# A change to a kernel

A Trainium2 kernel in raw Bass. Each change is traced through the code before it is run; then its result is given, and at the end why.

## The inputs

From the reference program:

~~~python
kernel_name = 'mk_adaln_ffn_d2_seqx_r8_b5ac9a'
~~~

The reference program's inputs, by name, type and shape:

~~~text
x: float32 [32, 32, 256]
itok_B_0_7: int32 [32]
fside_8xS_0: float32 [8, 32]
itok_B_1_198: int32 [32]
L0_cond_weights: float32 [8, 32, 32]
L0_ffn_w1: float32 [1024, 256]
L0_ffn_b1: float32 [1024]
L0_ffn_w2: float32 [256, 1024]
L0_ffn_b2: float32 [256]
L1_cond_weights: float32 [200, 32, 32]
L1_ffn_wa: float32 [256, 16]
L1_ffn_rg: float32 [16, 256, 128]
L1_ffn_rgb: float32 [16, 128]
L1_ffn_rw1: float32 [16, 256, 128]
L1_ffn_rb1: float32 [16, 128]
L1_ffn_rw2: float32 [16, 128, 256]
L1_ffn_rb2: float32 [16, 256]
L1_ffn_sg: float32 [2, 256, 128]
L1_ffn_sgb: float32 [2, 128]
L1_ffn_sw1: float32 [2, 256, 128]
L1_ffn_sb1: float32 [2, 128]
L1_ffn_sw2: float32 [2, 128, 256]
L1_ffn_sb2: float32 [2, 256]
~~~

## The kernel

This version passes the check below. Parts that the changes do not touch are left out, as marked.

~~~python
import numpy as np
import concourse.bass as bass
from concourse import mybir
from contextlib import ExitStack
P = 128
B, C, D = 32, 32, 256
NT = B * C // P
BT = P // C
KD = D // P
F1 = 1024
KF = F1 // P
E, SH, TOPK = 16, 2, 2
F = 128
N0, N1 = 8, 200
EPS_RMS, EPS_Q, QMAX = 1e-6, 1e-5, 127.0
MAGIC = 1.5 * 2.0 ** 23
NS = (B * C * TOPK + E * (P - 1)) // P
RING = 4
WCOLS = 3 * D
DO = 2 * D
def gate_at(k):
    return 2 * F * k
def up_at(k):
    return 2 * F * k + F
def adaln_moe(nc, x, idx, table0, table1, w1t, b1, w2t, b2, wa, wshared, bshared, wrouted, brouted, bdown, out):
    f32, bf16, i32, u32 = mybir.dt.float32, mybir.dt.bfloat16, mybir.dt.int32, mybir.dt.uint32
    ALU, ACT, AX = mybir.AluOpType, mybir.ActivationFunctionType, mybir.AxisListType
    ctx = ExitStack()
    with ctx:
        def sb(name, shape, dt=f32):
            return ctx.enter_context(nc.sbuf_tensor(name, shape, dt))
        def ps(name, shape, dt=f32):
            return ctx.enter_context(nc.psum_tensor(name, shape, dt))
        def sem(name):
            return ctx.enter_context(nc.semaphore(name))
        def sems(name, n):
            return [sem(f"{name}{i}") for i in range(n)]
        slot_in = nc.dram_tensor("slot_in", [NS * P, D], f32).ap()
        slot_out = nc.dram_tensor("slot_out", [NS * P, D], f32).ap()
        idx_sb = sb("idx_sb", [P, 2, B], i32)
        pidx = sb("pidx", [P, 1], i32)
        cidx = sb("cidx", [P, 1], i32)
        rowidx = sb("rowidx", [P, 2, NT], i32)
        cond0 = sb("cond0", [P, NT, C + 1])
        cond1 = sb("cond1", [P, NT, C])
        blk0 = sb("blk0", [P, NT, P])
        blk1 = sb("blk1", [P, NT, P])
        blkmask = sb("blkmask", [P, BT])
        x_sb = sb("x_sb", [P, NT, D])
        xb_sb = sb("xb_sb", [P, NT, D])
        x1_sb = sb("x1_sb", [P, NT, D])
        y_sb = sb("y_sb", [P, NT, D])
        yT_sb = sb("yT_sb", [P, KD, NT, P])
        raw = sb("raw", [P, 2 * KD * F1])
        w1_sb = raw[:, 0:KD * F1].rearrange("p (k o) -> p k o", k=KD)
        w2_sb = raw[:, KD * F1:].rearrange("p (k o) -> p k o", k=KF)
        brow = raw[:, :].rearrange("p (e n) -> p e n", e=E)
        w1s = sb("w1s", [P, KD, F1], bf16)
# ... lines 59 to 64 left out
        bdown_sb = sb("bdown_sb", [E + SH, D])
        ones_f = sb("ones_f", [P, P])
        ones_b = sb("ones_b", [P, P], bf16)
        before_b = sb("before_b", [P, P], bf16)
        ident_f = sb("ident_f", [P, P])
        ident_b = sb("ident_b", [P, P], bf16)
        zeros = sb("zeros", [P, 1, D])
        h0 = sb("h0", [P, NT, D])
        junk = sb("junk", [P, F1])
        junk0 = sb("junk0", [P, 2, D])
        st = [sb(f"stats{n}", [P, 8, NT]) for n in range(2)]
        halfneg = sb("halfneg", [P, NT])
        arena = sb("arena", [P, (NT + 4) * F1])
# ... lines 78 to 81 left out
        picked = arena[:, 0:NT * TOPK * D].rearrange("p (g n) -> p g n", g=NT)
# ... lines 83 to 88 left out
        topf = sb("topf", [P, NT, TOPK])
# ... lines 90 to 103 left out
        first = sb("first", [P, E])
# ... lines 105 to 109 left out
        slot = sb("slot", [P, NT, TOPK], i32)
        past = sb("past", [P, NS, E])
        texf = sb("texf", [P, NS])
        tex = sb("tex", [P, NS], i32)
        wsh = sb("wsh", [P, SH, WCOLS])
        bsh = sb("bsh", [P, 2, SH])
        shg = sb("shg", [P, 2, 4 * P])
        shy = sb("shy", [P, SH, NT * P])
        base = x1_sb
        xr = x_sb[:, 0:RING, :]
        xrT = sb("xrT", [P, 2, KD, P])
        gub = sb("gub", [P, 2, 2 * F])
        gl = sb("gl", [P, 2, F])
        yr = sb("yr", [P, 2, F])
        yrT = sb("yrT", [P, 2, P])
        bt = sb("bt", [P, RING, 2 * F])
        rr = x_sb[:, RING:2 * RING, :]
        res = h0
        SS, AMAX, VAR, RINV, LIM, INV, SCALE, DEQ = range(8)
        S = [ps(f"S{i}", [P, 512]) for i in range(2)]
        T = [ps(f"T{i}", [P, 512]) for i in range(2)]
        M = [ps(f"M{i}", [P, 1024]) for i in range(2)]
        def T_f(i, n):
            return T[i][:, 0:n * P].rearrange("p (k m) -> p k m", m=P)
        def group(names):
            return (sem(n) for n in names.split())
        d_idx, d_x, d_w1, d_w2, d_b, d_bx, d_wa, d_wsh, d_zero, d_brow = group("d_idx d_x d_w1 d_w2 d_b d_bx d_wa d_wsh d_zero d_brow")
        d_cond0 = sems("d_cond0_", NT)
        d_cond1, d_scatter, d_out = group("d_cond1 d_scatter d_out")
        d_we, d_xr, d_rr = sems("d_we", E), sems("d_xr", RING), sems("d_rr", RING)
        d_pick = sems("d_pick", NT)
        p_const, p_pow, p_blk1, p_xb, p_own, p_bias = group("p_const p_pow p_blk1 p_xb p_own p_bias")
        v_own, v_zero, v_row, v_blk0, v_abs, v_mean, v_h0, v_max0, v_var, v_scale = group(
            "v_own v_zero v_row v_blk0 v_abs v_mean v_h0 v_max0 v_var v_scale")
        v_turned, v_pre, v_max1, v_x1, v_chosen, v_comb, v_slot, v_tex = group(
            "v_turned v_pre v_max1 v_x1 v_chosen v_comb v_slot v_tex")
        v_shy, v_base, v_xrT, v_gub, v_yr, v_res = group("v_shy v_base v_xrT v_gub v_yr v_res")
        a_sign, a_sq0, a_rq0, a_gelu, a_sq1, a_rq1, a_y, a_aff, a_shg, a_gl, a_yrT, a_rr = group(
            "a_sign a_sq0 a_rq0 a_gelu a_sq1 a_rq1 a_y a_aff a_shg a_gl a_yrT a_rr")
        t_mean, t_c0, t_turn, t_mm1, t_mm2, t_c1, t_logit, t_rank, t_tot = group(
            "t_mean t_c0 t_turn t_mm1 t_mm2 t_c1 t_logit t_rank t_tot")
        t_sh, t_base, t_xr, t_gu, t_yr, t_dn = group("t_sh t_base t_xr t_gu t_yr t_dn")
        HALF = NT // 2
        LAG_UP, LAG_GELU, LAG_MAX, LAG_Q1, LAG_TURN, LAG_DOWN, LAG_C1, LAG_YT, LAG_LOGIT = 1, 2, 3, 7, 8, 9, 10, 11, 12
        STEPS = NT + LAG_LOGIT
        def at(i, lag):
            return i - lag if 0 <= i - lag < NT else None
        turns = {}
        for i in range(STEPS):
# ... lines 159 to 165 left out
        def _(sp):
            sp.dma_start(idx_sb[:, :, :], idx.partition_broadcast(P)).then_inc(d_idx, 16)
            sp.dma_start(w1_sb, w1t.rearrange("(k p) o -> p k o", p=P)).then_inc(d_w1, 16)
            sp.wait_ge(d_cond0[HALF - 1], 16)
            sp.dma_start(w2_sb, w2t.rearrange("(k p) o -> p k o", p=P)).then_inc(d_w2, 16)
            sp.dma_start(b1_sb[:, :], b1.partition_broadcast(P)).then_inc(d_b, 16)
            sp.dma_start(wa_sb[:, :, :], wa.rearrange("(k p) e -> p k e", p=P)).then_inc(d_wa, 16)
            sp.dma_start(bdown_sb[:, :], bdown).then_inc(d_wa, 16)
            for e in range(SH):
                sp.dma_start(wsh[:, e, :], wshared[e]).then_inc(d_wsh, 16)
            sp.dma_start(bsh[:, :, :], bshared).then_inc(d_wsh, 16)
            sp.wait_ge(v_zero, 1)
            sp.wait_ge(t_c0, NT)
            sp.dma_start(slot_in.rearrange("(t p) d -> p t d", p=P),
                         zeros[:, :, :].to_broadcast([P, NS, D])).then_inc(d_zero, 16)
            sp.wait_ge(a_sign, 2)
            sp.wait_ge(v_abs, 2)
            sp.dma_start(brow, brouted.partition_broadcast(P)).then_inc(d_brow, 16)
            for e in range(E):
                last = ((e + 1) * WCOLS - 1) // F1
                sp.wait_ge(a_rq1, min(last + 1, NT))
                if last >= NT:
                    sp.wait_ge(a_gelu, NT)
                if last >= NT + 2:
                    sp.wait_ge(t_turn, turns["q1b", NT - 1] + 1)
                sp.dma_start(wres[:, e, :], wrouted[e]).then_inc(d_we[e], 16)
            def load(t, s, n):
                if n:
                    sp.wait_ge(t_xr, t - RING + 1)
                sp.dma_start(xr[:, s, :], slot_in[bass.ds(t * P, P), :]).then_inc(d_xr[s], 16)
            def store(t, s):
                sp.wait_ge(a_rr, t + 1)
                sp.dma_start(slot_out[bass.ds(t * P, P), :], rr[:, s, :]).then_inc(d_rr[s], 16)
            sp.wait_ge(d_scatter, 16 * NT * TOPK)
            for t in range(RING):
                load(t, t, 0)
            for i in range(NS + 3):
                if i + RING < NS:
                    load(i + RING, i % RING, i // RING + 1)
                if 0 <= (t := i - 3) < NS:
                    store(t, t % RING)
            for g in range(NT):
                sp.wait_ge(v_res, g + 1)
                sp.dma_start(out[g * P:(g + 1) * P, :], res[:, g, :]).then_inc(d_out, 16)
            sp.wait_ge(d_out, 16 * NT)
        @block.gpsimd
        def _(pool):
            nc.gpsimd.iota(pidx[:, :], [[0, 1]], base=0, channel_multiplier=1).then_inc(p_const, 1)
            own = 0
            def made(ins):
                nonlocal own
                own += 1
                ins.then_inc(p_own, 1)
                pool.wait_ge(p_own, own)
            made(nc.gpsimd.memset(blkmask[:, :], 1.0))
            made(nc.gpsimd.affine_select(out=blkmask[:, :], in_=blkmask[:, :], pattern=[[-C, BT]], compare_op=ALU.is_ge,
                                         fill=0.0, base=0, channel_multiplier=1))
            nc.gpsimd.affine_select(out=blkmask[:, :], in_=blkmask[:, :], pattern=[[C, BT]], compare_op=ALU.is_ge,
                                    fill=0.0, base=C - 1, channel_multiplier=-1).then_inc(p_const, 1)
            pool.wait_ge(v_row, 1)
            for g in range(NT):
                nc.gpsimd.indirect_dma_start(cond0[:, g, :], None, table0,
                                             bass.IndirectOffsetOnAxis(ap=rowidx[:, 0, g:g + 1], axis=0)).then_inc(d_cond0[g], 16)
            made(nc.gpsimd.memset(ident_f[:, :], 0.0))
            nc.gpsimd.affine_select(out=ident_f[:, :], in_=ident_f[:, :], pattern=[[-1, P]], compare_op=ALU.not_equal,
                                    fill=1.0, base=0, channel_multiplier=1).then_inc(p_const, 1)
            nc.gpsimd.memset(halfneg[:, :], -0.5).then_inc(p_const, 1)
            def inverse_root(layer, half):
                c = slice(half * HALF, (half + 1) * HALF)
                pool.wait_ge(v_var, 2 * layer + half + 1)
                nc.gpsimd.tensor_tensor(st[layer][:, RINV, c], st[layer][:, VAR, c], halfneg[:, c], ALU.pow).then_inc(p_pow, 1)
            for g in range(NT):
                nc.gpsimd.indirect_dma_start(cond1[:, g, :], None, table1,
                                             bass.IndirectOffsetOnAxis(ap=rowidx[:, 1, g:g + 1], axis=0)).then_inc(d_cond1, 16)
            pool.wait_ge(p_const, 4)
            inverse_root(0, 0)
            inverse_root(0, 1)
            made(nc.gpsimd.memset(before_b[:, :], 0.0))
            nc.gpsimd.affine_select(out=before_b[:, :], in_=before_b[:, :], pattern=[[-1, P]], compare_op=ALU.is_ge,
                                    fill=1.0, base=0, channel_multiplier=1).then_inc(p_const, 1)
            made(nc.gpsimd.memset(lower[:, :, :], 0.0))
            nc.gpsimd.affine_select(out=lower[:, :, :], in_=lower[:, :, :], pattern=[[-1, E], [1, E]], compare_op=ALU.is_ge,
                                    fill=1.0, base=0, channel_multiplier=0).then_inc(p_const, 1)
            nc.gpsimd.iota(eidx[:, :], [[1, E]], base=0, channel_multiplier=0,
                           allow_small_or_imprecise_dtypes=True).then_inc(p_const, 1)
            nc.gpsimd.iota(tidx[:, :], [[1, NS]], base=0, channel_multiplier=0,
                           allow_small_or_imprecise_dtypes=True).then_inc(p_const, 1)
            nc.gpsimd.iota(full[:, :], [[P, NT]], base=0, channel_multiplier=0,
                           allow_small_or_imprecise_dtypes=True).then_inc(p_const, 1)
            nc.gpsimd.memset(comb[:, :, E:E + SH], 1.0).then_inc(p_const, 1)
            pool.wait_ge(d_cond1, 16 * NT)
            for g in range(NT):
                nc.gpsimd.tensor_tensor(blk1[:, g, :].rearrange("p (q c) -> p q c", q=BT),
                                        cond1[:, g, :].unsqueeze(1).to_broadcast([P, BT, C]),
                                        blkmask[:, :].unsqueeze(2).to_broadcast([P, BT, C]), ALU.mult).then_inc(p_blk1, 1)
            pool.wait_ge(d_x, 32)
            pool.wait_ge(d_bx, 16)
            for g in range(NT):
                nc.gpsimd.tensor_tensor(xb_sb[:, g, :], x_sb[:, g, :], b2_sb[:, :], ALU.add).then_inc(p_xb, 1)
                if g == HALF - 1:
                    inverse_root(1, 0)
            inverse_root(1, 1)
            pool.wait_ge(v_slot, 1)
            pool.wait_ge(a_y, NT)
            pool.wait_ge(d_zero, 16)
            for g in range(NT):
                for k in range(TOPK):
                    nc.gpsimd.indirect_dma_start(slot_in, bass.IndirectOffsetOnAxis(ap=slot[:, g, k:k + 1], axis=0),
                                                 y_sb[:, g, :], None).then_inc(d_scatter, 16)
            pool.wait_ge(v_tex, 1)
            pool.wait_ge(d_brow, 16)
            for t in range(NS):
                if t % 8 == 0:
                    exs = nc.values_load_multi_w_load_instructions(
                        tex[0:1, t:min(t + 8, NS)], engines=[mybir.EngineType.Pool], min_val=0, max_val=E - 1,
                        skip_runtime_bounds_check_because="the routing keeps it below the number of experts")[1]
                e = exs[t % 8]
                if t >= RING:
                    pool.wait_ge(v_gub, t - RING + 1)
                nc.gpsimd.tensor_copy(bt[:, t % RING, :], brow[:, bass.ds(e, 1), :].rearrange("p a n -> p (a n)")).then_inc(p_bias, 1)
            for s in range(RING):
                pool.wait_ge(d_rr[s], 16 * len(range(s, NS, RING)))
            for g in range(NT):
                for k in range(TOPK):
                    nc.gpsimd.indirect_dma_start(picked[:, g, k * D:(k + 1) * D], None, slot_out,
                                                 bass.IndirectOffsetOnAxis(ap=slot[:, g, k:k + 1], axis=0)).then_inc(d_pick[g], 16)
        @block.scalar
        def _(act):
            act.dma_start(x_sb[:, 0:HALF, :], x[0:HALF * P].rearrange("(g p) d -> p g d", p=P)).then_inc(d_x, 16)
            act.dma_start(x_sb[:, HALF:NT, :], x[HALF * P:].rearrange("(g p) d -> p g d", p=P)).then_inc(d_x, 16)
            act.dma_start(b2_sb[:, :], b2.partition_broadcast(P)).then_inc(d_bx, 16)
            act.wait_ge(d_w1, 16)
            nc.scalar.activation(w1s[:, :, :], w1_sb, ACT.Sign).then_inc(a_sign, 1)
            def square0(g):
                act.wait_ge(v_h0, g + 1)
                if g >= 2:
                    act.wait_ge(a_sq0, g - 1)
                nc.scalar.activation(junk0[:, g % 2, :], h0[:, g, :], ACT.Square, accum_out=st[0][:, SS, g:g + 1]).then_inc(a_sq0, 1)
            def round0(g):
                act.wait_ge(v_scale, g // HALF + 1)
                if g >= 2:
                    act.wait_ge(t_turn, turns["q0", g - 2] + 1)
                nc.scalar.activation(rq0[:, g % 2, :], h0[:, g, :], ACT.Copy, bias=MAGIC,
                                     scale=st[0][:, SCALE, g:g + 1]).then_inc(a_rq0, 1)
# ... lines 310 to 312 left out
            for i in range(STEPS):
                if (g := at(i, LAG_GELU)) is not None:
                    act.wait_ge(v_pre, g + 1)
                    nc.scalar.activation(hid[:, g, :], pre[:, g % 2, :], ACT.Gelu).then_inc(a_gelu, 1)
                    act.wait_ge(a_gelu, g + 1)
                    nc.scalar.activation(junk[:, :], hid[:, g, :], ACT.Square, accum_out=st[1][:, SS, g:g + 1]).then_inc(a_sq1, 1)
                if (g := at(i, LAG_C1)) is not None:
                    act.wait_ge(t_c1, g + 1)
                    nc.scalar.activation(y_sb[:, g, :], S[1][:, 0:D], ACT.Copy).then_inc(a_y, 1)
                if (g := at(i, LAG_Q1)) is not None:
                    act.wait_ge(v_scale, g // HALF + 3)
                    if g >= 2:
                        act.wait_ge(t_turn, turns["q1b", g - 2] + 1)
                    nc.scalar.activation(rq[:, g % 2, :], hid[:, g, :], ACT.Copy, bias=MAGIC,
                                         scale=st[1][:, SCALE, g:g + 1]).then_inc(a_rq1, 1)
# ... lines 328 to 331 left out
                if i == 0:
                    act.wait_ge(d_w2, 16)
                    nc.scalar.activation(w2s[:, :, :], w2_sb, ACT.Sign).then_inc(a_sign, 1)
            act.wait_ge(t_logit, NT)
            nc.scalar.activation(aff[:, :, :], M[0][:, 0:NT * E].rearrange("p (g e) -> p g e", e=E), ACT.Sigmoid).then_inc(a_aff, 1)
            act.wait_ge(d_wsh, 16 * (SH + 1))
            for n in range(2 * SH):
                act.wait_ge(t_sh, n + 1)
                if n >= 2:
                    act.wait_ge(v_shy, n - 1)
                nc.scalar.activation(shg[:, n % 2, :], M[1 - n % 2][:, 0:4 * P], ACT.Gelu,
                                     bias=bsh[:, 0, n % SH:n % SH + 1]).then_inc(a_shg, 1)
            def gate(t, b, first):
                act.wait_ge(v_gub, t + 1)
                if not first:
                    act.wait_ge(v_yr, t - 1)
                nc.scalar.activation(gl[:, b, :], gub[:, b, 0:F], ACT.Gelu).then_inc(a_gl, 1)
            def turned(t, b, first):
                act.wait_ge(t_yr, t + 1)
                if not first:
                    act.wait_ge(t_dn, t - 1)
                nc.scalar.activation(yrT[:, b, :], M[1][:, b * 512:b * 512 + P], ACT.Copy).then_inc(a_yrT, 1)
            def rows(t, b, s, n):
                act.wait_ge(t_dn, t + 1)
                if n:
                    act.wait_ge(d_rr[s], 16 * n)
                nc.scalar.activation(rr[:, s, :], S[b][:, 0:D], ACT.Copy).then_inc(a_rr, 1)
            for i in range(NS + 3):
                if 0 <= (t := i - 3) < NS:
# ... lines 361 to 366 left out
        def _(dve):
            own = 0
            def then(ins):
                nonlocal own
                own += 1
                ins.then_inc(v_own, 1)
                dve.wait_ge(v_own, own)
            dve.wait_ge(p_const, 1)
            then(nc.vector.tensor_scalar(cidx[:, :], pidx[:, :], C - 1, None, ALU.bitwise_and))
            nc.vector.memset(zeros[:, :, :], 0.0).then_inc(v_zero, 1)
            nc.vector.memset(ones_b[:, :], 1.0)
            nc.vector.memset(ones_f[:, :], 1.0).then_inc(v_zero, 1)
            dve.wait_ge(d_idx, 16)
            for b in range(BT):
                r = slice(b * C, (b + 1) * C)
                last = nc.vector.tensor_scalar(rowidx[r, :, :], idx_sb[r, :, :].rearrange("p l (g b) -> p l g b", b=BT)[:, :, :, b],
                                               float(C), cidx[r, :], ALU.mult, ALU.add)
            last.then_inc(v_row, 1)
            dve.wait_ge(p_const, 2)
            def block0(g):
                dve.wait_ge(d_cond0[g], 16)
                nc.vector.tensor_tensor(blk0[:, g, :].rearrange("p (q c) -> p q c", q=BT),
                                        cond0[:, g, 0:C].unsqueeze(1).to_broadcast([P, BT, C]),
                                        blkmask[:, :].unsqueeze(2).to_broadcast([P, BT, C]), ALU.mult).then_inc(v_blk0, 1)
            def stats0(g):
                dve.wait_ge(t_c0, g + 1)
                nc.vector.tensor_scalar(h0[:, g, :], S[g % 2][:, 0:D], cond0[:, g, C:C + 1], None, ALU.add).then_inc(v_h0, 1)
                dve.wait_ge(v_h0, g + 1)
                nc.vector.tensor_reduce(st[0][:, AMAX, g:g + 1], h0[:, g, :], AX.X, ALU.max, apply_absolute_value=True).then_inc(v_max0, 1)
            def abs_sum(n, w, d):
                dve.wait_ge(d, 16)
                nc.vector.tensor_reduce(wabs[:, n:n + 1], w, AX.XY, ALU.add, apply_absolute_value=True).then_inc(v_abs, 1)
            def mean(n):
                dve.wait_ge(t_mean, n + 1)
                nc.vector.tensor_scalar(wmean[:, n:n + 1], (M[0], S[1])[n][:, n:n + 1], 1.0 / (D * F1), None, ALU.mult).then_inc(v_mean, 1)
                dve.wait_ge(v_mean, n + 1)
# ... lines 403 to 415 left out
            def turned(kind, g, dst, n, rounded):
                u = turns[kind, g]
                dve.wait_ge(t_turn, u + 1)
                if rounded:
                    nc.vector.tensor_scalar(dst, T_f(u % 2, n), -MAGIC, None, ALU.add).then_inc(v_turned, 1)
                else:
                    nc.vector.tensor_copy(dst, T_f(u % 2, n)).then_inc(v_turned, 1)
# ... lines 423 to 434 left out
            for i in range(STEPS):
# ... lines 436 to 455 left out
                if (g := at(i, LAG_UP)) is not None:
# ... lines 457 to 459 left out
                    nc.vector.scalar_tensor_tensor(pre[:, g % 2, :], M[g % 2][:, :], st[0][:, DEQ, g:g + 1], b1_sb[:, :],
                                                   ALU.mult, ALU.add).then_inc(v_pre, 1)
                if (g := at(i, LAG_DOWN)) is not None:
                    dve.wait_ge(t_mm2, g + 1)
                    dve.wait_ge(p_xb, g + 1)
                    nc.vector.scalar_tensor_tensor(x1_sb[:, g, :], S[0][:, 0:D], st[1][:, DEQ, g:g + 1], xb_sb[:, g, :],
                                                   ALU.mult, ALU.add).then_inc(v_x1, 1)
                if (g := at(i, LAG_YT)) is not None:
                    turned("y", g, yT_sb[:, :, g, :], KD, False)
# ... lines 469 to 472 left out
                last = nc.vector.max(top[:, g, :], aff[:, g, :])
            then(last)
            for g in range(NT):
                last = nc.vector.max_index(topi[:, g, :], top[:, g, :], aff[:, g, :])
            then(last)
            then(nc.vector.tensor_copy(topf[:, :, :], topi[:, :, 0:TOPK]))
            dve.wait_ge(p_const, 10)
            then(nc.vector.tensor_tensor(oneh[:, :, :, :], topf[:, :, :].unsqueeze(3).to_broadcast([P, NT, TOPK, E]),
                                         eidx[:, :].unsqueeze(1).unsqueeze(1).to_broadcast([P, NT, TOPK, E]), ALU.is_equal))
            nc.vector.tensor_tensor(chosen[:, :, :], oneh[:, :, 0, :], oneh[:, :, 1, :], ALU.add).then_inc(v_chosen, 1)
            then(nc.vector.tensor_tensor(psum2[:, :], top[:, :, 0], top[:, :, 1], ALU.add))
            then(nc.vector.reciprocal(psum2[:, :], psum2[:, :]))
            then(nc.vector.tensor_tensor(prob[:, :, :], top[:, :, 0:TOPK], psum2[:, :].unsqueeze(2).to_broadcast([P, NT, TOPK]), ALU.mult))
            then(nc.vector.tensor_tensor(onep[:, :, :, :], oneh[:, :, :, :], prob[:, :, :].unsqueeze(3).to_broadcast([P, NT, TOPK, E]), ALU.mult))
            nc.vector.tensor_tensor(comb[:, :, 0:E], onep[:, :, 0, :], onep[:, :, 1, :], ALU.add).then_inc(v_comb, 1)
            dve.wait_ge(t_tot, 1)
            then(nc.vector.tensor_tensor(more[:, :, :], S[1][:, P:P + E].unsqueeze(2).to_broadcast([P, E, NT]),
# ... lines 490 to 498 left out
            then(nc.vector.tensor_reduce(slotf[:, :, :], placed[:, :, :, :], AX.X, ALU.add))
            nc.vector.tensor_copy(slot[:, :, :], slotf[:, :, :]).then_inc(v_slot, 1)
            then(nc.vector.tensor_tensor(endt[:, :], first[:, :], ntile[:, :], ALU.add))
            then(nc.vector.tensor_tensor(past[:, :, :], endt[:, :].unsqueeze(1).to_broadcast([P, NS, E]),
                                         tidx[:, :].unsqueeze(2).to_broadcast([P, NS, E]), ALU.is_le))
            then(nc.vector.tensor_reduce(texf[:, :], past[:, :, :], AX.X, ALU.add))
            nc.vector.tensor_scalar(tex[:, :], texf[:, :], E - 1.0, None, ALU.min).then_inc(v_tex, 1)
            for h in range(2):
                u = turns["comb", h]
                dve.wait_ge(t_turn, u + 1)
                nc.vector.tensor_copy(combT[:, h * 4:(h + 1) * 4, :], T_f(u % 2, 4)[0:E + SH]).then_inc(v_turned, 1)
            for n in range(2 * SH):
                dve.wait_ge(a_shg, n + 1)
                nc.vector.scalar_tensor_tensor(shy[:, n % SH, (n // SH) * 4 * P:(n // SH + 1) * 4 * P], M[1 - n % 2][:, 4 * P:8 * P],
                                               bsh[:, 1, n % SH:n % SH + 1], shg[:, n % 2, :], ALU.add, ALU.mult).then_inc(v_shy, 1)
            for g in range(NT):
                then(nc.vector.tensor_tensor(base[:, g, :], x1_sb[:, g, :], y_sb[:, g, :], ALU.add))
                dve.wait_ge(t_base, g + 1)
                nc.vector.tensor_tensor(base[:, g, :], base[:, g, :], S[g % 2][:, 0:D], ALU.add).then_inc(v_base, 1)
            def rows_turned(t, b, first):
                dve.wait_ge(t_xr, t + 1)
                if not first:
                    dve.wait_ge(t_gu, t - 1)
                nc.vector.tensor_copy(xrT[:, b, :, :], T_f(b, KD)).then_inc(v_xrT, 1)
            def biased(t, b, s, first):
                dve.wait_ge(t_gu, t + 1)
                dve.wait_ge(p_bias, t + 1)
                if not first:
                    dve.wait_ge(a_gl, t - 1)
                nc.vector.tensor_tensor(gub[:, b, :], M[0][:, b * 512:b * 512 + 2 * F], bt[:, s, :], ALU.add).then_inc(v_gub, 1)
            def gated(t, b, first):
                dve.wait_ge(a_gl, t + 1)
                if not first:
                    dve.wait_ge(t_yr, t - 1)
                nc.vector.tensor_tensor(yr[:, b, :], gub[:, b, F:2 * F], gl[:, b, :], ALU.mult).then_inc(v_yr, 1)
            for i in range(-1, NS + 1):
                if 0 <= (t := i + 1) < NS:
                    rows_turned(t, t % 2, t < 2)
                if 0 <= (t := i - 1) < NS:
                    gated(t, t % 2, t < 2)
                if 0 <= (t := i) < NS:
                    biased(t, t % 2, t % RING, t < 2)
            for g in range(NT):
                dve.wait_ge(d_pick[g], 32)
                then(nc.vector.scalar_tensor_tensor(base[:, g, :], picked[:, g, 0:D], prob[:, g, 0:1], base[:, g, :], ALU.mult, ALU.add))
                nc.vector.scalar_tensor_tensor(res[:, g, :], picked[:, g, D:2 * D], prob[:, g, 1:2], base[:, g, :],
                                               ALU.mult, ALU.add).then_inc(v_res, 1)
        @block.tensor
        def _(pe):
            def mm(o, l, r, start=True, stop=True):
                return nc.tensor.matmul(o, l, r, start=start, stop=stop)
            def turn(kind, g, blocks, rows=P):
                u = turns[kind, g]
                if u >= 2:
                    pe.wait_ge(v_turned, u - 1)
                for k, b in enumerate(blocks):
                    last = nc.tensor.transpose(T_f(u % 2, len(blocks))[0:rows, k, :], b, ident_f[:, :])
                last.then_inc(t_turn, 1)
            def mean(n):
                pe.wait_ge(v_abs, n + 1)
                mm((M[0], S[1])[n][:, n:n + 1], ones_f[:, :], wabs[:, n:n + 1]).then_inc(t_mean, 1)
            def condition0(g):
                pe.wait_ge(v_blk0, g + 1)
                if g >= 2:
                    pe.wait_ge(v_h0, g - 1)
                mm(S[g % 2][:, 0:D], blk0[:, g, :], x_sb[:, g, :]).then_inc(t_c0, 1)
            pe.wait_ge(v_zero, 2)
            mean(0)
            pe.wait_ge(d_x, 32)
            for g in range(HALF):
                condition0(g)
            pe.wait_ge(p_const, 3)
            pe.wait_ge(a_sign, 1)
            for i in range(STEPS):
# ... lines 573 to 577 left out
                if i == HALF:
                    pe.wait_ge(v_h0, NT)
                    mean(1)
                if (g := at(i, LAG_UP)) is not None:
# ... lines 582 to 584 left out
                    if g == 0:
                        pe.wait_ge(v_mean, 1)
                    for n in range(2):
                        for k in range(KD):
# ... lines 589 to 614 left out
                if (g := at(i, LAG_LOGIT)) is not None:
                    pe.wait_ge(v_turned, turns["y", g] + 1)
                    pe.wait_ge(v_pre, NT)
                    pe.wait_ge(d_wa, 32)
                    for k in range(KD):
                        last = mm(M[0][:, g * E:(g + 1) * E], yT_sb[:, k, g, :], wa_sb[:, k, :], k == 0, k == KD - 1)
                    last.then_inc(t_logit, 1)
            pe.wait_ge(d_wsh, 16 * (SH + 1))
            def shared(n):
                e, h = n % SH, n // SH
                if n >= 2:
                    pe.wait_ge(v_shy, n - 1)
                elif n == 1:
                    pe.wait_ge(a_aff, 1)
                for o, at_ in ((0, gate_at), (4 * P, up_at)):
                    for k in range(KD):
                        last = mm(M[1 - n % 2][:, o:o + 4 * P], wsh[:, e, at_(k):at_(k) + F],
                                  yT_sb[:, k, 4 * h:4 * h + 4, :], k == 0, k == KD - 1)
                last.then_inc(t_sh, 1)
            shared(0)
            shared(1)
            pe.wait_ge(v_chosen, 1)
            pe.wait_ge(a_y, NT)
            pe.wait_ge(p_const, 10)
            mm(S[1][:, 0:NT * E], before_b[:, :], chosen[:, :, :], True, False)
            for s in range(1, NT):
                last = mm(S[1][:, s * E:NT * E], ones_b[:, :], chosen[:, 0:NT - s, :], False, s == NT - 1)
            last.then_inc(t_rank, 1)
            for g in range(NT):
                last = mm(S[1][:, P:P + E], ones_b[:, :], chosen[:, g, :], g == 0, g == NT - 1)
# ... lines 645 to 650 left out
            pe.wait_ge(v_turned, turns["comb", 1] + 1)
            pe.wait_ge(v_shy, 4)
            for g in range(NT):
                if g >= 2:
                    pe.wait_ge(v_base, g - 1)
                else:
                    pe.wait_ge(v_slot, 1)
# ... lines 658 to 661 left out
            def turn_rows(t, b, s, n, first):
                pe.wait_ge(d_xr[s], 16 * (n + 1))
                if not first:
                    pe.wait_ge(v_xrT, t - 1)
                for k in range(KD):
                    last = nc.tensor.transpose(T_f(b, KD)[:, k, :], xr[:, s, k * P:(k + 1) * P], ident_f[:, :])
                last.then_inc(t_xr, 1)
            def experts(t, n):
                return nc.values_load_multi_w_load_instructions(
                    tex[0:1, t:t + n], engines=[mybir.EngineType.PE], min_val=0, max_val=E - 1,
                    skip_runtime_bounds_check_because="the routing keeps it below the number of experts")[1]
            def up(t, b, e, first):
                pe.wait_ge(v_xrT, t + 1)
                if not first:
                    pe.wait_ge(v_gub, t - 1)
                for k in range(KD):
                    last = mm(M[0][:, b * 512:b * 512 + 2 * F], xrT[:, b, k, :],
                              wres[:, bass.ds(e, 1), gate_at(k):gate_at(k) + 2 * F].rearrange("p a n -> p (a n)"), k == 0, k == KD - 1)
                last.then_inc(t_gu, 1)
            def turn_gated(t, b, first):
                pe.wait_ge(v_yr, t + 1)
                if not first:
                    pe.wait_ge(a_yrT, t - 1)
                nc.tensor.transpose(M[1][:, b * 512:b * 512 + P], yr[:, b, :], ident_f[:, :]).then_inc(t_yr, 1)
            def down(t, b, e, first):
                pe.wait_ge(a_yrT, t + 1)
                if not first:
                    pe.wait_ge(a_rr, t - 1)
                mm(S[b][:, 0:D], yrT[:, b, :], wres[:, bass.ds(e, 1), DO:DO + D].rearrange("p a n -> p (a n)")).then_inc(t_dn, 1)
# ... lines 691 to 708 left out
def pack_experts(g, u, d):
    n = g.shape[0]
    gu = np.stack([w.reshape(n, KD, P, F) for w in (g, u)], axis=3)
    return np.concatenate([gu.transpose(0, 2, 1, 3, 4).reshape(n, P, 2 * KD * F), d], axis=2)
def kernel(**inputs):
# ... lines 714 to 734 left out
    args = [nc.dram_tensor(k, a.shape, mybir.dt.from_np(a.dtype), kind="ExternalInput").ap() for k, a in arrays.items()]
    out = nc.dram_tensor("out", [B * C, D], mybir.dt.float32, kind="ExternalOutput").ap()
# ... lines 737 to 740 left out
~~~

## The check

Each version is built for the chip and then run in the instruction-level simulator with its race detector on. The run must end, and the outputs must be finite and agree with the reference within bounds. A version can fail by a data race, a semaphore race, a deadlock, NaN or inf, wrong values, a read of memory that it has not written, or a refusal by the build. The simulator fills memory that was never written with NaN and refuses most reads of bytes that still belong to an earlier tile. The race detector takes semaphore waits and drains, with what follows from them, as order. Queue order serves between TensorE's matmuls and transposes, except in the row-tile case below; on another engine it does not order a compute instruction's write after an earlier compute instruction's read, whatever the distance. It also counts as data races, when nothing orders them, two engines on one PSUM bank and 32-partition quadrant, reads included; two matmuls from different row tiles of one tiling mode into one bank and quadrant; and two Pool instructions in which different Q7 cores both read or both write the same 16 partitions, the cores being counted from each operand's start partition. A wait on an engine's compute instruction covers its earlier compute instructions. Most reads of SBUF or PSUM bytes last written under another tensor's name are refused, padding included.

## Change 1, to the kernel above

~~~diff
--- before.py
+++ after.py
@@ -18,6 +18,7 @@
 RING = 4
 WCOLS = 3 * D
 DO = 2 * D
+SECOND, PLACE, ROW = D, D + 1, D + 2
 def gate_at(k):
     return 2 * F * k
 def up_at(k):
@@ -35,8 +36,8 @@
             return ctx.enter_context(nc.semaphore(name))
         def sems(name, n):
             return [sem(f"{name}{i}") for i in range(n)]
-        slot_in = nc.dram_tensor("slot_in", [NS * P, D], f32).ap()
-        slot_out = nc.dram_tensor("slot_out", [NS * P, D], f32).ap()
+        slot_in = nc.dram_tensor("slot_in", [NS * P, ROW], f32).ap()
+        token_out = nc.dram_tensor("token_out", [NT * P * TOPK + NS * P, D], f32).ap()
         idx_sb = sb("idx_sb", [P, 2, B], i32)
         pidx = sb("pidx", [P, 1], i32)
         cidx = sb("cidx", [P, 1], i32)
@@ -49,7 +50,7 @@
         x_sb = sb("x_sb", [P, NT, D])
         xb_sb = sb("xb_sb", [P, NT, D])
         x1_sb = sb("x1_sb", [P, NT, D])
-        y_sb = sb("y_sb", [P, NT, D])
+        y_sb = sb("y_sb", [P, NT, ROW])
         yT_sb = sb("yT_sb", [P, KD, NT, P])
         raw = sb("raw", [P, 2 * KD * F1])
         w1_sb = raw[:, 0:KD * F1].rearrange("p (k o) -> p k o", k=KD)
@@ -68,7 +69,8 @@
         before_b = sb("before_b", [P, P], bf16)
         ident_f = sb("ident_f", [P, P])
         ident_b = sb("ident_b", [P, P], bf16)
-        zeros = sb("zeros", [P, 1, D])
+        empty = sb("empty", [P, 1, D + 1])
+        spare = sb("spare", [P, NS])
         h0 = sb("h0", [P, NT, D])
         junk = sb("junk", [P, F1])
         junk0 = sb("junk0", [P, 2, D])
@@ -116,14 +118,14 @@
         shg = sb("shg", [P, 2, 4 * P])
         shy = sb("shy", [P, SH, NT * P])
         base = x1_sb
-        xr = x_sb[:, 0:RING, :]
+        xr = sb("xr", [P, RING, ROW])
+        dest = sb("dest", [P, NS], i32)
         xrT = sb("xrT", [P, 2, KD, P])
         gub = sb("gub", [P, 2, 2 * F])
         gl = sb("gl", [P, 2, F])
         yr = sb("yr", [P, 2, F])
         yrT = sb("yrT", [P, 2, P])
-        bt = sb("bt", [P, RING, 2 * F])
-        rr = x_sb[:, RING:2 * RING, :]
+        rr = x_sb[:, 0:RING, :]
         res = h0
         SS, AMAX, VAR, RINV, LIM, INV, SCALE, DEQ = range(8)
         S = [ps(f"S{i}", [P, 512]) for i in range(2)]
@@ -133,22 +135,23 @@
             return T[i][:, 0:n * P].rearrange("p (k m) -> p k m", m=P)
         def group(names):
             return (sem(n) for n in names.split())
-        d_idx, d_x, d_w1, d_w2, d_b, d_bx, d_wa, d_wsh, d_zero, d_brow = group("d_idx d_x d_w1 d_w2 d_b d_bx d_wa d_wsh d_zero d_brow")
+        d_idx, d_x, d_w1, d_w2, d_b, d_bx, d_wa, d_wsh, d_empty, d_brow = group("d_idx d_x d_w1 d_w2 d_b d_bx d_wa d_wsh d_empty d_brow")
         d_cond0 = sems("d_cond0_", NT)
         d_cond1, d_scatter, d_out = group("d_cond1 d_scatter d_out")
         d_we, d_xr, d_rr = sems("d_we", E), sems("d_xr", RING), sems("d_rr", RING)
         d_pick = sems("d_pick", NT)
-        p_const, p_pow, p_blk1, p_xb, p_own, p_bias = group("p_const p_pow p_blk1 p_xb p_own p_bias")
-        v_own, v_zero, v_row, v_blk0, v_abs, v_mean, v_h0, v_max0, v_var, v_scale = group(
-            "v_own v_zero v_row v_blk0 v_abs v_mean v_h0 v_max0 v_var v_scale")
+        p_const, p_pow, p_blk1, p_xb, p_own = group("p_const p_pow p_blk1 p_xb p_own")
+        v_own, v_empty, v_row, v_blk0, v_abs, v_mean, v_h0, v_max0, v_var, v_scale = group(
+            "v_own v_empty v_row v_blk0 v_abs v_mean v_h0 v_max0 v_var v_scale")
         v_turned, v_pre, v_max1, v_x1, v_chosen, v_comb, v_slot, v_tex = group(
             "v_turned v_pre v_max1 v_x1 v_chosen v_comb v_slot v_tex")
-        v_shy, v_base, v_xrT, v_gub, v_yr, v_res = group("v_shy v_base v_xrT v_gub v_yr v_res")
+        v_shy, v_base, v_xrT, v_dest, v_gub, v_yr, v_res = group("v_shy v_base v_xrT v_dest v_gub v_yr v_res")
         a_sign, a_sq0, a_rq0, a_gelu, a_sq1, a_rq1, a_y, a_aff, a_shg, a_gl, a_yrT, a_rr = group(
             "a_sign a_sq0 a_rq0 a_gelu a_sq1 a_rq1 a_y a_aff a_shg a_gl a_yrT a_rr")
         t_mean, t_c0, t_turn, t_mm1, t_mm2, t_c1, t_logit, t_rank, t_tot = group(
             "t_mean t_c0 t_turn t_mm1 t_mm2 t_c1 t_logit t_rank t_tot")
         t_sh, t_base, t_xr, t_gu, t_yr, t_dn = group("t_sh t_base t_xr t_gu t_yr t_dn")
+        P_SPARE, P_ALL = 11, 12
         HALF = NT // 2
         LAG_UP, LAG_GELU, LAG_MAX, LAG_Q1, LAG_TURN, LAG_DOWN, LAG_C1, LAG_YT, LAG_LOGIT = 1, 2, 3, 7, 8, 9, 10, 11, 12
         STEPS = NT + LAG_LOGIT
@@ -174,10 +177,13 @@
             for e in range(SH):
                 sp.dma_start(wsh[:, e, :], wshared[e]).then_inc(d_wsh, 16)
             sp.dma_start(bsh[:, :, :], bshared).then_inc(d_wsh, 16)
-            sp.wait_ge(v_zero, 1)
+            sp.wait_ge(v_empty, 1)
             sp.wait_ge(t_c0, NT)
-            sp.dma_start(slot_in.rearrange("(t p) d -> p t d", p=P),
-                         zeros[:, :, :].to_broadcast([P, NS, D])).then_inc(d_zero, 16)
+            slots = slot_in.rearrange("(t p) d -> p t d", p=P)
+            sp.dma_start(slots[:, :, 0:D + 1], empty[:, :, :].to_broadcast([P, NS, D + 1])).then_inc(d_empty, 16)
+            sp.wait_ge(p_const, P_SPARE)
+            sp.dma_start(slots[:, :, PLACE:ROW], spare[:, :].unsqueeze(2),
+                         allow_slow_non_contiguous=True).then_inc(d_empty, 16)
             sp.wait_ge(a_sign, 2)
             sp.wait_ge(v_abs, 2)
             sp.dma_start(brow, brouted.partition_broadcast(P)).then_inc(d_brow, 16)
@@ -192,18 +198,16 @@
             def load(t, s, n):
                 if n:
                     sp.wait_ge(t_xr, t - RING + 1)
+                    sp.wait_ge(v_dest, t - RING + 1)
                 sp.dma_start(xr[:, s, :], slot_in[bass.ds(t * P, P), :]).then_inc(d_xr[s], 16)
-            def store(t, s):
-                sp.wait_ge(a_rr, t + 1)
-                sp.dma_start(slot_out[bass.ds(t * P, P), :], rr[:, s, :]).then_inc(d_rr[s], 16)
             sp.wait_ge(d_scatter, 16 * NT * TOPK)
-            for t in range(RING):
-                load(t, t, 0)
-            for i in range(NS + 3):
-                if i + RING < NS:
-                    load(i + RING, i % RING, i // RING + 1)
-                if 0 <= (t := i - 3) < NS:
-                    store(t, t % RING)
+            for t in range(NS):
+                load(t, t % RING, t // RING)
+            for s in range(RING):
+                sp.wait_ge(d_rr[s], 16 * len(range(s, NS, RING)))
+            for g in range(NT):
+                sp.dma_start(picked[:, g, :], token_out[g * P * TOPK:(g + 1) * P * TOPK, :].rearrange("(p k) d -> p (k d)", k=TOPK)
+                             ).then_inc(d_pick[g], 16)
             for g in range(NT):
                 sp.wait_ge(v_res, g + 1)
                 sp.dma_start(out[g * P:(g + 1) * P, :], res[:, g, :]).then_inc(d_out, 16)
@@ -252,6 +256,10 @@
                            allow_small_or_imprecise_dtypes=True).then_inc(p_const, 1)
             nc.gpsimd.iota(full[:, :], [[P, NT]], base=0, channel_multiplier=0,
                            allow_small_or_imprecise_dtypes=True).then_inc(p_const, 1)
+            nc.gpsimd.iota(y_sb[:, :, PLACE], [[TOPK * P, NT]], base=0, channel_multiplier=TOPK,
+                           allow_small_or_imprecise_dtypes=True).then_inc(p_const, 1)
+            nc.gpsimd.iota(spare[:, :], [[P, NS]], base=TOPK * P * NT, channel_multiplier=1,
+                           allow_small_or_imprecise_dtypes=True).then_inc(p_const, 1)
             nc.gpsimd.memset(comb[:, :, E:E + SH], 1.0).then_inc(p_const, 1)
             pool.wait_ge(d_cond1, 16 * NT)
             for g in range(NT):
@@ -267,28 +275,18 @@
             inverse_root(1, 1)
             pool.wait_ge(v_slot, 1)
             pool.wait_ge(a_y, NT)
-            pool.wait_ge(d_zero, 16)
+            pool.wait_ge(d_empty, 32)
             for g in range(NT):
                 for k in range(TOPK):
                     nc.gpsimd.indirect_dma_start(slot_in, bass.IndirectOffsetOnAxis(ap=slot[:, g, k:k + 1], axis=0),
                                                  y_sb[:, g, :], None).then_inc(d_scatter, 16)
-            pool.wait_ge(v_tex, 1)
-            pool.wait_ge(d_brow, 16)
+            def send(t, s):
+                pool.wait_ge(a_rr, t + 1)
+                pool.wait_ge(v_dest, t + 1)
+                nc.gpsimd.indirect_dma_start(token_out, bass.IndirectOffsetOnAxis(ap=dest[:, t:t + 1], axis=0),
+                                             rr[:, s, :], None).then_inc(d_rr[s], 16)
             for t in range(NS):
-                if t % 8 == 0:
-                    exs = nc.values_load_multi_w_load_instructions(
-                        tex[0:1, t:min(t + 8, NS)], engines=[mybir.EngineType.Pool], min_val=0, max_val=E - 1,
-                        skip_runtime_bounds_check_because="the routing keeps it below the number of experts")[1]
-                e = exs[t % 8]
-                if t >= RING:
-                    pool.wait_ge(v_gub, t - RING + 1)
-                nc.gpsimd.tensor_copy(bt[:, t % RING, :], brow[:, bass.ds(e, 1), :].rearrange("p a n -> p (a n)")).then_inc(p_bias, 1)
-            for s in range(RING):
-                pool.wait_ge(d_rr[s], 16 * len(range(s, NS, RING)))
-            for g in range(NT):
-                for k in range(TOPK):
-                    nc.gpsimd.indirect_dma_start(picked[:, g, k * D:(k + 1) * D], None, slot_out,
-                                                 bass.IndirectOffsetOnAxis(ap=slot[:, g, k:k + 1], axis=0)).then_inc(d_pick[g], 16)
+                send(t, t % RING)
         @block.scalar
         def _(act):
             act.dma_start(x_sb[:, 0:HALF, :], x[0:HALF * P].rearrange("(g p) d -> p g d", p=P)).then_inc(d_x, 16)
@@ -318,7 +316,7 @@
                     nc.scalar.activation(junk[:, :], hid[:, g, :], ACT.Square, accum_out=st[1][:, SS, g:g + 1]).then_inc(a_sq1, 1)
                 if (g := at(i, LAG_C1)) is not None:
                     act.wait_ge(t_c1, g + 1)
-                    nc.scalar.activation(y_sb[:, g, :], S[1][:, 0:D], ACT.Copy).then_inc(a_y, 1)
+                    nc.scalar.activation(y_sb[:, g, 0:D], S[1][:, 0:D], ACT.Copy).then_inc(a_y, 1)
                 if (g := at(i, LAG_Q1)) is not None:
                     act.wait_ge(v_scale, g // HALF + 3)
                     if g >= 2:
@@ -373,9 +371,10 @@
                 dve.wait_ge(v_own, own)
             dve.wait_ge(p_const, 1)
             then(nc.vector.tensor_scalar(cidx[:, :], pidx[:, :], C - 1, None, ALU.bitwise_and))
-            nc.vector.memset(zeros[:, :, :], 0.0).then_inc(v_zero, 1)
+            nc.vector.memset(empty[:, :, 0:D], 0.0)
+            nc.vector.memset(empty[:, :, D:], -1.0).then_inc(v_empty, 1)
             nc.vector.memset(ones_b[:, :], 1.0)
-            nc.vector.memset(ones_f[:, :], 1.0).then_inc(v_zero, 1)
+            nc.vector.memset(ones_f[:, :], 1.0).then_inc(v_empty, 1)
             dve.wait_ge(d_idx, 16)
             for b in range(BT):
                 r = slice(b * C, (b + 1) * C)
@@ -476,7 +475,8 @@
                 last = nc.vector.max_index(topi[:, g, :], top[:, g, :], aff[:, g, :])
             then(last)
             then(nc.vector.tensor_copy(topf[:, :, :], topi[:, :, 0:TOPK]))
-            dve.wait_ge(p_const, 10)
+            then(nc.vector.tensor_copy(y_sb[:, :, SECOND], topf[:, :, 1]))
+            dve.wait_ge(p_const, P_ALL)
             then(nc.vector.tensor_tensor(oneh[:, :, :, :], topf[:, :, :].unsqueeze(3).to_broadcast([P, NT, TOPK, E]),
                                          eidx[:, :].unsqueeze(1).unsqueeze(1).to_broadcast([P, NT, TOPK, E]), ALU.is_equal))
             nc.vector.tensor_tensor(chosen[:, :, :], oneh[:, :, 0, :], oneh[:, :, 1, :], ALU.add).then_inc(v_chosen, 1)
@@ -512,34 +512,46 @@
                 nc.vector.scalar_tensor_tensor(shy[:, n % SH, (n // SH) * 4 * P:(n // SH + 1) * 4 * P], M[1 - n % 2][:, 4 * P:8 * P],
                                                bsh[:, 1, n % SH:n % SH + 1], shg[:, n % 2, :], ALU.add, ALU.mult).then_inc(v_shy, 1)
             for g in range(NT):
-                then(nc.vector.tensor_tensor(base[:, g, :], x1_sb[:, g, :], y_sb[:, g, :], ALU.add))
+                then(nc.vector.tensor_tensor(base[:, g, :], x1_sb[:, g, :], y_sb[:, g, 0:D], ALU.add))
                 dve.wait_ge(t_base, g + 1)
                 nc.vector.tensor_tensor(base[:, g, :], base[:, g, :], S[g % 2][:, 0:D], ALU.add).then_inc(v_base, 1)
-            def rows_turned(t, b, first):
+            def experts(t, n):
+                return nc.values_load_multi_w_load_instructions(
+                    tex[0:1, t:t + n], engines=[mybir.EngineType.DVE], min_val=0, max_val=E - 1,
+                    skip_runtime_bounds_check_because="the routing keeps it below the number of experts")[1]
+            def rows_turned(t, b, s, first):
                 dve.wait_ge(t_xr, t + 1)
                 if not first:
                     dve.wait_ge(t_gu, t - 1)
                 nc.vector.tensor_copy(xrT[:, b, :, :], T_f(b, KD)).then_inc(v_xrT, 1)
-            def biased(t, b, s, first):
+                nc.vector.scalar_tensor_tensor(dest[:, bass.ds(t, 1)], xr[:, s, SECOND:PLACE], texf[:, bass.ds(t, 1)],
+                                               xr[:, s, PLACE:ROW], ALU.is_equal, ALU.add).then_inc(v_dest, 1)
+            def biased(t, b, e, first):
                 dve.wait_ge(t_gu, t + 1)
-                dve.wait_ge(p_bias, t + 1)
                 if not first:
                     dve.wait_ge(a_gl, t - 1)
-                nc.vector.tensor_tensor(gub[:, b, :], M[0][:, b * 512:b * 512 + 2 * F], bt[:, s, :], ALU.add).then_inc(v_gub, 1)
+                nc.vector.tensor_tensor(gub[:, b, :], M[0][:, b * 512:b * 512 + 2 * F],
+                                        brow[:, bass.ds(e, 1), :].rearrange("p a n -> p (a n)"), ALU.add).then_inc(v_gub, 1)
             def gated(t, b, first):
                 dve.wait_ge(a_gl, t + 1)
                 if not first:
                     dve.wait_ge(t_yr, t - 1)
                 nc.vector.tensor_tensor(yr[:, b, :], gub[:, b, F:2 * F], gl[:, b, :], ALU.mult).then_inc(v_yr, 1)
+            dve.wait_ge(d_brow, 16)
+            ex = {}
+            dve.wait_ge(v_tex, 1)
             for i in range(-1, NS + 1):
+                if 0 <= i < NS and i % 8 == 0:
+                    n = min(8, NS - i)
+                    ex.update(zip(range(i, i + n), experts(i, n)))
                 if 0 <= (t := i + 1) < NS:
-                    rows_turned(t, t % 2, t < 2)
+                    rows_turned(t, t % 2, t % RING, t < 2)
                 if 0 <= (t := i - 1) < NS:
                     gated(t, t % 2, t < 2)
                 if 0 <= (t := i) < NS:
-                    biased(t, t % 2, t % RING, t < 2)
-            for g in range(NT):
-                dve.wait_ge(d_pick[g], 32)
+                    biased(t, t % 2, ex.pop(t), t < 2)
+            for g in range(NT):
+                dve.wait_ge(d_pick[g], 16)
                 then(nc.vector.scalar_tensor_tensor(base[:, g, :], picked[:, g, 0:D], prob[:, g, 0:1], base[:, g, :], ALU.mult, ALU.add))
                 nc.vector.scalar_tensor_tensor(res[:, g, :], picked[:, g, D:2 * D], prob[:, g, 1:2], base[:, g, :],
                                                ALU.mult, ALU.add).then_inc(v_res, 1)
@@ -562,7 +574,7 @@
                 if g >= 2:
                     pe.wait_ge(v_h0, g - 1)
                 mm(S[g % 2][:, 0:D], blk0[:, g, :], x_sb[:, g, :]).then_inc(t_c0, 1)
-            pe.wait_ge(v_zero, 2)
+            pe.wait_ge(v_empty, 2)
             mean(0)
             pe.wait_ge(d_x, 32)
             for g in range(HALF):
@@ -635,7 +647,7 @@
             shared(1)
             pe.wait_ge(v_chosen, 1)
             pe.wait_ge(a_y, NT)
-            pe.wait_ge(p_const, 10)
+            pe.wait_ge(p_const, P_ALL)
             mm(S[1][:, 0:NT * E], before_b[:, :], chosen[:, :, :], True, False)
             for s in range(1, NT):
                 last = mm(S[1][:, s * E:NT * E], ones_b[:, :], chosen[:, 0:NT - s, :], False, s == NT - 1)
~~~

### Trace

1. Hunks in order.
- Constants `SECOND, PLACE, ROW` = 256, 257, 258.
- DRAM: `slot_in` is [3968, 258]; `slot_out` becomes `token_out`, [2048 + 3968, 256] (NS = 4080 // 128 = 31).
- `y_sb` is 258 wide; `zeros` becomes `empty` [P,1,257]; `spare` is new.
- `xr` gets its own tensor, `dest` is new, `bt` goes, `rr` moves to `x_sb[:, 0:4]`.
- Semaphores: `d_zero`/`v_zero` renamed, `p_bias` removed, `v_dest` added, P_SPARE = 11, P_ALL = 12.
- SP: two fill DMAs; `load` also waits `v_dest`; the stores go; SP fetches `picked`.
- Pool: two iotas added; bias copies and gathers replaced by `send`.
- ACT writes `y_sb[:, g, 0:D]`.
- DVE: fills `empty`, writes SECOND, computes `dest`, reads `brow` by register, waits `d_pick` at 16.
- PE: the `v_zero` wait renamed, the `p_const` wait raised from 10 to P_ALL.

2. Do 11 and 12 count `p_const` correctly? The Pool increments are pidx 1, blkmask 2, ident_f 3, halfneg 4, before_b 5, lower 6, eidx 7, tidx 8, full 9, the PLACE iota 10, spare 11, comb 12. The constants match, and all increments come from one queue in order.

3. Can the new SP wait `sp.wait_ge(p_const, P_SPARE)` lock up? Pool reaches `spare` after `inverse_root(0, 1)`, which needs `v_var` 2. That rests on layer-0 statistics, hence on x, cond0, idx and w1, and through the queues on b1 and w2. SP issued w1, w2, b1, wa and the shared weights before this wait, and `t_c0` NT was already demanded. Nothing Pool needs up to there comes from `brow` or `wres`, which follow on SP. No cycle shows in the printed lines; the layer-0 scale lines are left out.

4. The fill. `empty[:, :, 0:D]` is 0 and `empty[:, :, D:]` is -1, the second memset carrying `v_empty`; a wait on it covers the first. The first DMA writes columns 0 to 256, the second column 257: disjoint bytes. Row 128t + p receives spare[p, t] = 2048 + 128t + p. The last is 2048 + 3840 + 127 = 6015, inside 6016 rows. The spare DMA has shape [128, 31, 1], so 3968 four-byte runs, 248 for each of 16 engines; the Trainium skill's DMA page puts the limit at 65,535 per engine. Slow but legal. Both increment `d_empty`, and the only wait is for 32, the total, so neither can stand in for the other.

5. Who writes each of the 258 columns of `y_sb` before the scatter reads them? ACT writes 0:256 and Pool waits `a_y` NT. DVE writes 256 by `then(...)`, before `v_slot`, which Pool waits. Pool itself writes 257, and its own later DMA is not ordered by the queue. The closing chain is DVE's `dve.wait_ge(p_const, P_ALL)`, passed before `v_slot`, so `pool.wait_ge(v_slot, 1)` carries the completed iota back. ACT's bytes are disjoint from both others. The iota shape is [P, 8] with pattern [[256, 8]], and the value is 256g + 2p, twice the token number.

6. `scalar_tensor_tensor(dest[:, t], xr[:, s, 256:257], texf[:, t], xr[:, s, 257:258], is_equal, add)`. Two SBUF inputs and the scalar all start at partition 0, so the quadrant hang does not arise. The fp32 scalar is a [P,1] operand; values below 2^24 are exact, and the output is i32. `texf` was closed by `then`. `xr` landed because DVE waited `t_xr` t + 1, and PE's `turn_rows` waited `d_xr[s]` before its transposes.

7. Is the destination the right row? For a live row `texf[t]` is the expert of tile t, and SECOND is the token's second choice. First choice gives 2·token, second gives 2·token + 1. For an empty row SECOND is -1, and `texf` runs 0 to 16, so no match; dest is that slot's spare row. `texf` is unclamped while `tex` is clamped; for tiles past the end `texf` = 16 meets only -1 rows. Rows 0 to 2047 are each written once, and spare rows are distinct per slot. No duplicate index occurs in one DMA or across them.

8. Reuse of the `xr` ring. load(4) goes to slot 0 and waits `t_xr` 1 and `v_dest` 1; load(17), slot 1, waits both at 14, tile 13 being the previous user; load(30), slot 2, waits 27, tile 26. Both readers are covered. Does waiting `v_dest` create a cycle? DVE's `dest(t)` follows `xrT(t)` directly and needs only `t_xr` t + 1, so it is ready whenever `xrT(t)` is.

9. `rr` now lies in `x_sb[:, 0:4]`. Its former readers are PE's condition matmuls and Pool's `xb` adds. ACT's first write waits `t_dn` 1, which descends from `t_xr`, from the loads, from `d_scatter`, from `y_sb`, and so from `v_x1`, which waited `p_xb`. Ordered. Within the ring, send(t) waits `a_rr` t + 1 and `v_dest` t + 1; ACT's `rows` waits `d_rr[s]` at 16·n before overwriting. The calls giving n are left out. Each slot has its own semaphore with one DMA in flight, which suits the page's warning on shared DMA semaphores.

10. `picked` shares `arena`, apparently with `wres` (that line is left out). SP waits `d_rr` for 8, 8, 8 and 7 DMAs, 31 in all. Each followed `a_rr`, which followed `t_dn`, so every PE read of expert weights is finished, as are all `token_out` writes. `"(p k) d -> p (k d)"` puts rows 2p and 2p + 1 in partition p, matching `prob` 0 and 1. One DMA per g, so 16 is the full count.

11. Removed `p_bias`: what went with it? It ordered `bt`, now gone, and carried `d_brow` and `v_tex`. DVE now waits both itself before the loop. `brow` has 4096 / 16 = 256 columns per expert, equal to 2F; in0 is PSUM and in1 is SBUF, one PSUM input only. `experts(0, 8)` loads at i = 0 before biased(0); at i = 24, n = 7. `ex.pop` empties each batch before the next.

12. Did `p_bias` also guard `gub` against overwriting while `gated(t-2)` reads it? Pool's wait there was `v_gub` t - 3, which says nothing of `gated(t-2)`, so no such order is lost. What orders it is PE's loop (left out): `up(t)` after `turn_gated(t-2)`, which waits `v_yr`. That loop is unchanged; its order cannot be confirmed here.

13. Space: +64 `y_sb`, +4 `empty`, +124 `spare`, +4128 `xr`, +124 `dest`, -4096 `bt`: about 350 bytes of growth per partition. The total cannot be formed.

14. Weighing: no fault found. The riskiest new access is the scatter's read of Pool's own PLACE column, closed by `dve.wait_ge(p_const, P_ALL)` ahead of `v_slot`; next is SP's write to `picked`, closed by the four `d_rr` waits. Remaining doubt lies in the builder's acceptance of the DVE register loads and the four-byte DMA, and in the lines left out. The forecast is a pass.

Verdict before the run: it passes the check (chance of passing: 86 in 100).

### Result

The version passed the check.

## Why change 1 passed

A near version deadlocked:

~~~text
DeadlockException: Deadlock detected!
simulate(): machine quiescent with 17 timeline(s) still parked — deadlock:
  core 0 I-1882: parked on SemWait { wait: SyncWait { sync_type: semaphore, id: 145, ant_name: Some("d_pick0"), wait_mode: sem_ge_imm, wait_value: Some(32), wait_reg: None }, receive_overhead_ns: 7 }
  core 0 I-210: parked on SemWait { wait: SyncWait { sync_type: semaphore, id: 182, ant_name: Some("v_res"), wait_mode: sem_ge_imm, wait_value: Some(1), wait_reg: None }, receive_overhead_ns: 0 }
[cut]
~~~

From that version to this one:

~~~diff
--- before.py
+++ after.py
@@ -552,5 +552,5 @@
                     biased(t, t % 2, ex.pop(t), t < 2)
             for g in range(NT):
-                dve.wait_ge(d_pick[g], 32)
+                dve.wait_ge(d_pick[g], 16)
                 then(nc.vector.scalar_tensor_tensor(base[:, g, :], picked[:, g, 0:D], prob[:, g, 0:1], base[:, g, :], ALU.mult, ALU.add))
                 nc.vector.scalar_tensor_tensor(res[:, g, :], picked[:, g, D:2 * D], prob[:, g, 1:2], base[:, g, :],
~~~

The riskiest count is the completion of `picked`. The earlier kernel filled each group with TOPK = 2 gathers, each ending in `.then_inc(d_pick[g], 16)`, so `dve.wait_ge(d_pick[g], 32)` matched 2 × 16. Change 1 fetches both rows of a token in one SP DMA per group, through `"(p k) d -> p (k d)"`, so `d_pick[g]` reaches 16 and no more. `dve.wait_ge(d_pick[g], 16)` keeps this right.

The near version kept 32, and that wait is its only difference. Its message shows one instruction parked on `d_pick0` at 32 and another on `v_res` at 1. The code ties them: DVE never passes group 0, so no `v_res` increment comes, and SP stays at `sp.wait_ge(v_res, g + 1)`.

The deciding rule comes from the code's increments and the message. The Trainium skill's DMA page adds that the full 16 of one DMA means its data has landed, so 16 is also enough. A chip would wait in the same way (not run).

The other fresh risk, Pool scattering the PLACE column it wrote itself, is closed by `dve.wait_ge(p_const, P_ALL)` before `v_slot`.

The trace in hindsight. The forecast was right. Step 10 decided it: "One DMA per g, so 16 is the full count."

Step 8 has a false clause: `dest(t)` "needs only `t_xr` t + 1". For t of 2 or more, `rows_turned` also issues `dve.wait_ge(t_gu, t - 1)` first; `xrT(t)` has the same wait, so the conclusion stands.

Step 12 is also false where it says that PE's left-out loop orders `gub` and that the order cannot be confirmed. The printed lines order it: before `biased(t)`, DVE issues `gated(t - 1)`, which waits `a_gl` t; ACT's `gate(t - 1)` had waited `v_gub` t; and that increment, from `biased(t - 1)`, covers the earlier `gated(t - 2)`.

The recounts hold: 12 `p_const` increments, 6016 rows, 31 sends as 8, 8, 8 and 7, and 348 bytes of growth.

Steps 3, 9 and 10 rest partly on left-out lines: the layer-0 scale, the path to `t_c1` and the n passed to `rows`, and the place of `wres`. The pass settles the doubt about the register loads and the four-byte DMA in the build and simulator, not on a chip.

To carry over. When several DMAs that increment one semaphore are merged into one, recount the total that semaphore can reach and compare it with every wait on it, including waits on other engines.
